# Batched deformable-convolution block with dense and gathered taps and channel attention

A Trainium2 kernel in raw Bass, and a series of changes to it. Each change is traced through the code, then its result is given.

The kernel runs 16 images through a software pipeline: every engine but Pool walks 24 slots per period, working on image n while it prepares image n + 1 and finishes image n - 1. Three of the nine deformable taps are dense: `row_tile` on PE makes row sums in `ps_r`, `weigh_tile` on the Vector engine multiplies them by column hats in place in `col_hat`, and `fold_dense` on PE accumulates them into `ps_y`. The other six taps are gathered from a DRAM table by the Pool queue, weighed on the Vector engine, turned and folded into the same `ps_y`. The SP queue refills the three `col_hat` buffers from `coord_table`. Counting semaphores such as `rows_made`, `tile_weighed` and `dense_folded` order the engines, and a `Chain` orders dependent instructions within one engine.

## The inputs

The reference program's inputs, by name, type and shape:

~~~text
x: float32 [16, 32, 64, 64]
L0_conv_weight: float32 [32, 32, 6, 6]
L0_conv_bias: float32 [32]
L1_conv_offset_w: float32 [18, 32, 3, 3]
L1_conv_offset_b: float32 [18]
L1_conv_prelu_a: float32 [1]
L1_conv_dconv_w: float32 [32, 4, 3, 3]
L1_conv_dconv_b: float32 [32]
L2_conv_conv_w: float32 [4, 32, 32, 3, 3]
L2_conv_ds_w: float32 [32, 32, 1, 1]
L2_conv_bn_gamma: float32 [5, 32]
L2_conv_bn_beta: float32 [5, 32]
L2_conv_bn_mean: float32 [5, 32]
L2_conv_bn_var: float32 [5, 32]
L3_conv_W_conv: float32 [32, 32, 3, 3]
L3_conv_b_conv: float32 [32]
L3_conv_W_edge: float32 [32, 32]
L3_conv_W_att1: float32 [4, 32]
L3_conv_b_att1: float32 [4]
L3_conv_W_att2: float32 [32, 4]
L3_conv_b_att2: float32 [32]
~~~

## The kernel

This version passes the check below. Parts that the changes do not touch are left out, as marked.

~~~python
from contextlib import ExitStack
import concourse.bass as bass
from concourse import mybir
F32 = mybir.dt.float32
BF16 = mybir.dt.bfloat16
I32 = mybir.dt.int32
ALU = mybir.AluOpType
ACT = mybir.ActivationFunctionType
AX = mybir.AxisListType
N, C, H, W = 16, 32, 64, 64
STRIPS = 4
P = STRIPS * C
RS = H // STRIPS
PIX = RS * W
HALF = PIX // 2
PR = RS + 2
TAPS = 9
CORNERS = 4
FREQ = 6
TR, TC = RS // 4, W // 4
NT = TR * TC
SUB = PIX // 128
Q = STRIPS * SUB
OFFC = 2 * TAPS
PARTS = 8
JB = Q // PARTS
IDX = 4
RING = 2 * JB
PATCH = CORNERS * C
CONVS = 4
DT = 3
GTAPS = TAPS - DT
CHUNKS = (GTAPS + 3) // 4
SLOTS = PARTS * DT
DSEL = DT * Q
ITEMS = DT * PARTS
XW = W + 1
XL = PR * XW + 2
XG = (H + 2) * XW
SHIFTS = 3
TAPC = SHIFTS * C
GW = 11
WIN = GW + 1
PAIRS = 3
WQ = 4
WT = WIN // WQ
ROWS = 2 * PAIRS + WIN
EPS = 1e-5
RELU_SCALE = 10.0 / 255.0
HT_SCALE = 10.0 / 127.0
MIN_SCALE = 2e-16
THETA = 0.7
ROUND = 12582912.0
BLOCKS = -(-(H * XW + W) // P)
TROWS = BLOCKS * P
PATCHES = [range(8 * i, min(8 * i + 8, BLOCKS)) for i in range(-(-BLOCKS // 8))]
NPATCH = len(PATCHES)
S_DVE = ["moments0", "spread0", "norm0"]
S_PE = ["mean0", "var0"]
S_ACT = ["std0"]
A_DVE = ["freqs", "inverse", "x1", "moments1", "spread1", "norm1", "offsets_read", "index", "selectors", "columns", "weights"]
A_PE = ([f"freq{a}" for a in range(FREQ)] + ["mean1", "var1", "offconva", "offconvb", "offsets"]
        + [f"patch{j}" for j in range(NPATCH)] + ["coords"])
A_ACT = ([f"freq{a}" for a in range(FREQ)] + ["conv", "std1", "offconva", "offconvb"]
         + [f"patch{j}" for j in range(NPATCH)] + ["coords", "hats"])
C_DVE = ["moments2", "spread2", "norm2", "relu0", "down", "relu1", "relu2", "x3", "moments3", "spread3", "norm3", "edges",
         "out"]
C_PE = ["mean2", "var2", "conv0a", "conv0b", "downa", "downb", "conv1a", "conv1b", "conv2a", "conv2b", "conv3a",
        "conv3b", "mean3", "var3", "edgea", "edgeb", "squeeze", "excite"]
LAST_READ = {8: "downb", 11: "conv1b", 14: "conv2b", 17: "conv3b", 23: "excite"}
C_ACT = ["std2", "conv0a", "conv0b", "downa", "downb", "conv1a", "conv1b", "conv2a", "conv2b", "conv3a", "conv3b",
         "std3", "edgea", "edgeb", "squeeze", "excite"]
V_BIAS0, V_BIASD, V_GAMMA, V_BETA, V_MEAN, V_VAR, V_BIAS3, V_ATT2 = 0, 1, 2, 7, 12, 17, 22, 23
NVEC = 24
def chunk_start(k):
    return min(4 * k, GTAPS - 4)
def dense_tap(e):
    return DT - 1 - e
def block_at(g, j):
    return j * PARTS + g
def live(n):
    return not isinstance(n, int) or 0 <= n < N
def live_s(n):
    return not isinstance(n, int) or 0 <= n <= N
def known_zero(n):
    return isinstance(n, int) and n == 0
class Events:
    def __init__(self, sem, names):
        self.sem, self.names = sem, names
    def at(self, n, name):
        return n * len(self.names) + self.names.index(name) + 1
class Chain:
    def __init__(self, eng, sem):
        self.eng, self.sem, self.n = eng, sem, 0
    def add(self, ins):
        self.n += 1
        ins.then_inc(self.sem, 1)
        return self.n
    def upto(self, n):
        self.eng.wait_ge(self.sem, n)
    def join(self):
        self.eng.wait_ge(self.sem, self.n)
    def step(self, ins):
        self.add(ins)
        self.join()
    def restart(self):
        if self.n:
            self.join()
            self.eng.sem_clear(self.sem)
            self.n = 0
def schedule(eng, chain, slot, prepare=None):
    def period(n):
        for s in range(SLOTS):
            slot(n, s)
    period(-2)
# ... lines 116 to 127 left out
def build(nc, x, w0, w1off, w1d, w2t, w2n, wds, w3t, w3e, watt1, watt2, vecs, off_bias, prelu_a, batt1, out):
    with ExitStack() as ctx:
        def sb(name, shape, dt=F32):
            return ctx.enter_context(nc.sbuf_tensor(name, shape, dt))
        def psum(name, shape):
            return ctx.enter_context(nc.psum_tensor(name, shape, F32))
        def sem(name):
            return ctx.enter_context(nc.semaphore(name))
        table = nc.dram_tensor("patch_table", [2 * TROWS, PATCH], F32).ap()
        coord_table = nc.dram_tensor("coord_table", [1 + 2 * ITEMS, ROWS * HALF], F32).ap()[1:, :]
        plane_act = nc.dram_tensor("plane_act", [C, XG + 2], BF16)
# ... lines 139 to 233 left out
        image_in = sem("image_in")
        coords_out = sem("coords_out")
        row_in_in = [sem(f"row_in_in{b}") for b in range(2)]
        col_hat_in = [sem(f"col_hat_in{b}") for b in range(3)]
        gathered = [sem(f"gathered{j}") for j in range(RING)]
        idx_placed = sem("idx_placed")
        weighted = sem("weighted")
        image_ready = sem("image_ready")
        row_in_read = sem("row_in_read")
        select_made = sem("select_made")
        rows_made = sem("rows_made")
        tile_weighed = sem("tile_weighed")
        dense_folded = sem("dense_folded")
        turned = sem("turned")
        copied = sem("copied")
        folded = sem("folded")
        conv_saved = sem("conv_saved")
        x2_ready = sem("x2_ready")
        t_flat, v_flat = wino[:, 0], wino[:, 1]
        wino_t = t_flat.rearrange("p (a b) -> p a b", a=FREQ)
        wino_v = v_flat.rearrange("p (a r b c) -> p a r b c", a=FREQ, r=TR, b=FREQ)
        wino_m = v_flat.rearrange("p (a x) -> p a x", a=FREQ)
        c_flat = wino_c[:].rearrange("p r b c -> p (r b c)")
        wino_y = c_flat[:, 0:16 * NT].rearrange("p (w r t) -> p w r t", w=4, r=4)
        taps_a = wino[:].rearrange("p a b -> p (a b)")[0:TAPC, 0:XG]
# ... lines 259 to 271 left out
        def strip_rows(t):
            return t[:, 1:1 + PR * XW].rearrange("p (r w) -> p r w", w=XW)
        rows_a, rows_c = strip_rows(xn_a), strip_rows(xn_c)
        inner_a, inner_c, inner_act = (strip_rows(t)[:, 1:RS + 1, 0:W] for t in (xn_a, xn_c, act_c))
        def tap_rows(t):
            return t.rearrange("p (r w) -> p r w", w=XW)
        taps_c_rows = tap_rows(taps_c[:])
        taps_act = taps_c[:].bitcast(BF16)[:, 0:XG]
        def rows(t):
            return t.rearrange("p (r w) -> p r w", w=W)
# ... lines 282 to 284 left out
        def raw_part(n):
            nonlocal o
            o += n
            return raw[:, o - n:o]
# ... lines 289 to 300 left out
        def copies(dst, src, ks):
            for k in ks:
                dx, s = divmod(k, STRIPS)
                lo = 1 + XW + s * RS * XW if s > 0 else dx
                hi = 1 + XW + (s + 1) * RS * XW if s < STRIPS - 1 else dx + XG
                yield dst[dx * C:(dx + 1) * C, lo - dx:hi - dx], src[s * C:(s + 1) * C, lo - s * RS * XW:hi - s * RS * XW]
        def first_image(n):
            return known_zero(n)
        def last_image(n):
            return isinstance(n, int) and n == N - 1
        n_weight_dmas = 0
        block = ctx.enter_context(nc.Block())
        @block.sync
        def _(sp):
# ... lines 315 to 318 left out
            def load_x(n):
                for s in range(STRIPS):
                    sp.dma_start(x0[s * C:(s + 1) * C, :],
                                 x[bass.ds(n, 1), :, s * RS:(s + 1) * RS, :].rearrange("n c r w -> (n c) (r w)")
                                 ).then_inc(x_in, 16)
            def halo(t, done):
                sp.dma_start(t[C:P, 0, 0:W], t[0:P - C, RS, 0:W]).then_inc(done, 16)
                sp.dma_start(t[0:P - C, RS + 1, 0:W], t[C:P, 1, 0:W]).then_inc(done, 16)
            def copy_taps(dst, src, done, shared):
                for to, frm in copies(dst, src, range(0, SHIFTS * STRIPS, 2 if shared else 1)):
                    sp.dma_start(to, frm).then_inc(done, 16)
            def store_plane(dst, src, done):
                for s in range(STRIPS):
                    sp.dma_start(dst.ap()[:, 1 + XW + s * RS * XW:1 + XW + (s + 1) * RS * XW],
                                 src[s * C:(s + 1) * C, 1 + XW:1 + XW + RS * XW]).then_inc(done, 16)
            def load_taps(dst, plane, done):
                for dx in range(SHIFTS):
                    sp.dma_start(dst[dx * C:(dx + 1) * C, :], plane.ap()[:, dx:dx + XG]).then_inc(done, 16)
# ... lines 337 to 350 left out
                        sp.dma_start(dst[s * C:(s + 1) * C, :], src).then_inc(weights_in, 16)
                for s in range(STRIPS):
                    sp.dma_start(w_att2[:, s * C:(s + 1) * C], watt2).then_inc(weights_in, 16)
                sp.dma_start(b_att1[:], batt1).then_inc(weights_in, 16)
                sp.dma_start(raw_dense, w1d[:, None, :].to_broadcast([C, WQ, TAPS * 4])).then_inc(weights_in, 16)
                sp.dma_start(raw_2t[0:TAPC, :], w2t).then_inc(weights_in, 16)
                sp.dma_start(raw_3t[0:TAPC, :], w3t).then_inc(weights_in, 16)
            n_weight_dmas = STRIPS * (len(later) + 1) + 4
            def load_cols(n, s):
                g, e = divmod(s, DT)
                part = coord_table[bass.ds((n % 2) * ITEMS + (dense_tap(e) * PARTS + g), 1), 2 * PAIRS * HALF:]
                if not known_zero(n) or s >= 3:
                    sp.wait_ge(dense_folded, (n * SLOTS + s - 2) * WT)
                if s == 0:
                    sp.wait_ge(coords_out, n * COORDS_OUT + COORDS_OUT)
                sp.dma_start(col_hat[s % 3][:].rearrange("p t x -> p (t x)"),
                             part.rearrange("o (w x) -> o w x", w=WQ).to_broadcast([C, WQ, WT * HALF])
                             ).then_inc(col_hat_in[s % 3], 16)
            def load_image(n):
                sp.wait_ge(table_out, (n + 1) * TABLE_OUT)
                for m in range(PAIRS):
                    for h in range(2):
                        src = table[bass.ds((n % 2) * TROWS + GW * (2 * m + h), H * XW), 0:2 * C]
                        sp.dma_start(image_next[h:P:2, m * WIN * C:(m + 1) * WIN * C].rearrange(
                            "p (u f) -> p u f", f=2 * C), src.rearrange("(y w) f -> y w f", w=XW)[:, 0:WIN:2]
                                     ).then_inc(image_in, 16)
            def store_patches(n, r):
                lo, hi = PATCHES[2 * r][0], PATCHES[-1 if r else 1][-1] + 1
                to = table[bass.ds((n % 2) * TROWS, TROWS), :].rearrange("(q p) f -> p q f", p=P)
                sp.wait_ge(a_act.sem, a_act.at(n, f"patch{NPATCH - 1 if r else 1}"))
                sp.dma_start(to[:, lo:hi, 0:2 * C], stage[:, lo:hi]).then_inc(table_out, 16)
                sp.dma_start(to[0:P - XW, lo:hi, 2 * C:], stage[XW:P, lo:hi]).then_inc(table_out, 16)
                lo = max(lo, 1)
                sp.dma_start(to[P - XW:P, lo - 1:hi - 1, 2 * C:], stage[0:XW, lo:hi]).then_inc(table_out, 16)
            def first(n, s):
                if s == 22:
                    sp.wait_ge(s_dve.sem, s_dve.at(n, "norm0"))
                    halo(rows_a, halo_a)
            def a(n, s):
# ... lines 390 to 403 left out
                if s == 21:
                    sp.wait_ge(a_act.sem, a_act.at(n, "hats"))
                    to = coord_table[bass.ds((n % 2) * ITEMS, ITEMS), :].rearrange("i (r j p) -> j i r p", r=ROWS, j=JB)
                    for j in range(JB):
                        sp.dma_start(to[j], coords_t[j * ITEMS:(j + 1) * ITEMS]).then_inc(coords_out, 16)
                if s == 22:
                    load_image(n)
# ... lines 411 to 451 left out
        def _(pool):
# ... lines 453 to 480 left out
            with pool.Fori(0, N) as n:
                with pool.Fori(0, PARTS // IDX) as quad:
                    pool.wait_ge(table_out, (n + 1) * TABLE_OUT)
                    for h in range(IDX):
                        pool.wait_ge(idx_placed, n * PARTS + quad * IDX + (h + 1))
                        for j in range(JB):
                            pool.wait_ge(weighted, freed)
                            pool.reg_add(freed, freed, 1)
                            for k in range(GTAPS):
                                i = j * GTAPS + k
                                nc.gpsimd.indirect_dma_start(
                                    out=ring[j][:, h % 2, k, :], out_offset=None, in_=table,
                                    in_offset=bass.IndirectOffsetOnAxis(ap=idx_part[:, h, i:i + 1], axis=0),
                                ).then_inc(gathered[(h % 2) * JB + j], 16)
        @block.scalar
        def _(act):
# ... lines 497 to 506 left out
            def prepare_rest():
                act.wait_ge(prep_pe, 1)
                nc.scalar.copy(w_down[:], ps_c[:, 0, 0:P]).then_inc(prep_act, 1)
            def place(n, g):
                if not known_zero(n) or g >= IDX:
                    act.wait_ge(weighted, (n * PARTS + g - 3) * JB + RING)
                nc.scalar.copy(idx_part[:, g % IDX, :].rearrange("p (j k) -> p j k", k=GTAPS),
                               idx_next[:].rearrange("p (j g k) -> p g j k", g=PARTS, k=GTAPS)[:, g]
                               ).then_inc(idx_placed, 1)
            def load_rows(n, s):
                g, e = divmod(s, DT)
                part = coord_table[bass.ds((n % 2) * ITEMS + (dense_tap(e) * PARTS + g), 1), 0:2 * PAIRS * HALF]
                if not known_zero(n) or s >= 2:
                    act.wait_ge(row_in_read, n * SLOTS + s - 1)
                if s == 0:
                    act.wait_ge(coords_out, n * COORDS_OUT + COORDS_OUT)
                nc.scalar.dma_start(row_in[s % 2][:].rearrange("p m x -> p (m x)"),
                                    part.rearrange("o (h x) -> o h x", h=2).to_broadcast([H, 2, PAIRS * HALF])
                                    ).then_inc(row_in_in[s % 2], 16)
            def make_select(n, s):
                u = n * SLOTS + s
                act.wait_ge(row_in_in[s % 2], (n * (SLOTS // 2) + s // 2 + 1) * 16)
                if not known_zero(n) or s >= 2:
                    act.wait_ge(rows_made, (u - 1) * WT)
                sel = select[s % 2][:]
                nc.scalar.activation(sel, row_in[s % 2][:], ACT.Abs, bias=minus_row[:]).then_inc(row_in_read, 1)
                act.wait_ge(row_in_read, u + 1)
                nc.scalar.activation(sel, sel, ACT.Relu, bias=one_col[:], scale=-1.0).then_inc(select_made, 1)
            def place_image(n, ts):
                act.wait_ge(image_in, n * (16 * 2 * PAIRS) + 16 * 2 * PAIRS)
                new = image_next.rearrange("p (m t w c) -> p m t c w", m=PAIRS, t=WT, w=WQ)
                for t in ts:
                    if not known_zero(n):
                        act.wait_ge(rows_made, n * (SLOTS * WT) - (WT - 1 - t))
                    nc.scalar.copy(image[:, :, t].rearrange("p m (c w) -> p m c w", w=WQ), new[:, :, t]).then_inc(image_ready, 1)
            def turn(n, g, k):
                part = n * PARTS + g
                act.wait_ge(turned, part * CHUNKS + (k + 1))
                if not known_zero(n) or g > 0:
                    act.wait_ge(folded, (part - 1) * CHUNKS + (k + 1))
                nc.scalar.copy(samples[:, k, :], ps_t[:]).then_inc(copied, 1)
            def save_conv(n, g):
                part = n * PARTS + g
                if g == 0 and not known_zero(n):
                    act.wait_ge(x2_ready, n)
                act.wait_ge(folded, (part + 1) * CHUNKS)
                nc.scalar.activation(conv_out[:, g * P:(g + 1) * P], ps_y[:], ACT.Identity,
                                     bias=vec[:, V_BIASD:V_BIASD + 1]).then_inc(conv_saved, 1)
            def std(e_pe, e_act, n, which, mv, ps):
                act.wait_ge(e_pe.sem, e_pe.at(n, "var" + which))
                nc.scalar.activation(mv[:, 4:5], ps[:, 0, 1:2], ACT.Sqrt, bias=eps_col[:]).then_inc(e_act.sem, 1)
            def freq(n, f):
                act.wait_ge(a_pe.sem, a_pe.at(n, f"freq{f}"))
                nc.scalar.copy(wino_m[:, f, :], ps_a[:, f % 2, 0:FREQ * NT]).then_inc(a_act.sem, 1)
            def first_conv(n):
                act.wait_ge(a_dve.sem, a_dve.at(n, "inverse"))
                dst = x1_next[:].rearrange("p (t r c w) -> p w r t c", t=TR, r=4, c=TC, w=4)
                src = wino_y.rearrange("p w r (t c) -> p w r t c", c=TC)
                for y in range(4):
# ... lines 566 to 568 left out
                    if y < 3:
                        chain.add(ins)
                ins.then_inc(a_act.sem, 1)
            def offsets(n):
                for h in range(2):
                    act.wait_ge(a_pe.sem, a_pe.at(n, "offconv" + "ab"[h]))
                    nc.scalar.activation(off_rows[:, h * HALF:(h + 1) * HALF], ps_a[:, h], ACT.Identity,
                                         bias=offb[:]).then_inc(a_act.sem, 1)
            def patches(n, js):
                for j in js:
# ... lines 579 to 582 left out
                    nc.scalar.copy(stage[:, qs[0]:qs[-1] + 1].rearrange("p q f -> p (q f)"),
                                   ps_a[:, j % 2, 0:len(qs) * 2 * C]).then_inc(a_act.sem, 1)
            def affine(n, name, i):
                for h in range(2):
                    act.wait_ge(c_pe.sem, c_pe.at(n, name + "ab"[h]))
                    nc.scalar.activation(t_c[:, h * HALF:(h + 1) * HALF] if i < 4 else t_d[:, h * HALF:(h + 1) * HALF],
                                         ps_c[:, h], ACT.Identity, bias=bn_bias[:, i:i + 1],
                                         scale=bn_scale[:, i:i + 1]).then_inc(c_act.sem, 1)
            def a_early(n, s):
# ... lines 592 to 595 left out
                    offsets(n)
                if s == 17:
                    patches(n, (2, 3))
                if s == 18:
                    act.wait_ge(a_dve.sem, a_dve.at(n, "index"))
                    place(n, 0)
                    place(n, 1)
                if s == 21:
                    act.wait_ge(a_dve.sem, a_dve.at(n, "columns"))
                    cols = coords_t[:, 2 * PAIRS:]
                    chain.step(nc.scalar.activation(cols, cols, ACT.Abs))
                    nc.scalar.activation(cols, cols, ACT.Relu, bias=one_col[0:DSEL], scale=-1.0).then_inc(a_act.sem, 1)
            def c_early(n, s):
                if s == 6:
                    act.wait_ge(out_stored, (n + 1) * (16 * STRIPS))
                    affine(n, "conv0", 0)
                if s == 7:
                    affine(n, "down", 4)
                if s in (9, 12, 15):
                    i = (s - 6) // 3
                    affine(n, f"conv{i}", i)
                if s == 19:
                    std(c_pe, c_act, n, "3", mv_c, ps_c)
                if s == 22:
                    for h in range(2):
                        act.wait_ge(c_pe.sem, c_pe.at(n, "edge" + "ab"[h]))
                        nc.scalar.activation(t_c[:, h * HALF:(h + 1) * HALF], ps_c[:, h], ACT.Identity, bias=bias3[:],
                                             accum_out=pool_c[:, h:h + 1]).then_inc(c_act.sem, 1)
                if s == 23:
                    act.wait_ge(c_pe.sem, c_pe.at(n, "excite"))
                    nc.scalar.activation(attn[:], ps_c[:, 1, 0:1], ACT.Sigmoid, bias=vec[:, V_ATT2:V_ATT2 + 1]
                                         ).then_inc(c_act.sem, 1)
            def first_late(n, s):
                if s == 21:
                    std(s_pe, s_act, n, "0", mv_s, ps_a)
            def a_late(n, s):
                if s == 9:
                    first_conv(n)
                if s == 11:
                    std(a_pe, a_act, n, "1", mv_a, ps_a)
                if s == 16:
                    patches(n, (0, 1))
                if s == 17:
                    patches(n, (4,))
                if s == 19:
                    act.wait_ge(a_pe.sem, a_pe.at(n, "coords"))
                    nc.scalar.copy(turned_in.rearrange("p d s -> p (d s)"), ps_a[0:DSEL, 0, 0:3 * P]).then_inc(a_act.sem, 1)
            def c_late(n, s):
                if s == 2:
                    std(c_pe, c_act, n, "2", mv_c, ps_c)
                if s == 22:
                    act.wait_ge(c_pe.sem, c_pe.at(n, "squeeze"))
                    nc.scalar.activation(hidden[:], ps_c[0:4, 0, 0:1], ACT.Relu, bias=b_att1[:],
                                         scale=1.0 / (H * W)).then_inc(c_act.sem, 1)
            def share_copies(dst, src, done):
                for to, frm in copies(dst, src, range(1, SHIFTS * STRIPS, 2)):
                    nc.scalar.dma_start(to, frm).then_inc(done, 16)
            def a_copies(n, s):
                if s == 12:
                    act.wait_ge(a_dve.sem, a_dve.at(n, "norm1"))
                    share_copies(taps_a, xn_a, taps_a_in)
            def c_copies(n, s):
                if s in (3, 19):
                    act.wait_ge(c_dve.sem, c_dve.at(n, "norm2" if s == 3 else "norm3"))
                    share_copies(taps_c[:], xn_c, taps_c_in)
                if s in (6, 9, 12):
                    act.wait_ge(c_dve.sem, c_dve.at(n, f"relu{(s - 6) // 3}"))
                    share_copies(taps_act, act_c, taps_act_in)
            def rows_ahead(n, s):
                if live(n + (s + 2) // SLOTS):
                    load_rows(n + (s + 2) // SLOTS, (s + 2) % SLOTS)
            def slot(n, s):
                g, e = divmod(s, DT)
                before = (n, g - 1) if g > 0 else (n - 1, PARTS - 1)
                if s == 0 and live(n):
                    place_image(n, (2,))
                if s != SLOTS - 2:
                    rows_ahead(n, s)
                if live(n + 1):
                    a_early(n + 1, s)
                if live(n - 1):
                    c_early(n - 1, s)
                if live(n + (s + 1) // SLOTS):
                    make_select(n + (s + 1) // SLOTS, (s + 1) % SLOTS)
                if e == 0 and live(n) and g < PARTS - 2:
                    place(n, g + 2)
                if e == 0 and live(before[0]):
                    save_conv(*before)
                if e == DT - 1 and live(n):
                    turn(n, g, 0)
                if s == SLOTS - 1 and live(n + 1):
                    place_image(n + 1, (0, 1))
                if e == DT - 1 and live(n):
                    turn(n, g, 1)
                if live_s(n + 2):
                    first_late(n + 2, s)
                if live(n + 1):
                    a_late(n + 1, s)
                if live(n - 1):
                    c_late(n - 1, s)
                if first_image(n + 1):
                    a_copies(n + 1, s)
                if last_image(n - 1):
                    c_copies(n - 1, s)
                if s == SLOTS - 2:
                    rows_ahead(n, s)
            schedule(act, chain, slot, prepare_rest)
        @block.vector
        def _(dve):
            v = nc.vector
            chain = Chain(dve, dve_chain)
            v.memset(w_freq[:], 0.0).then_inc(prep_dve, 1)
            chain.add(v.memset(w_off[:], 0.0))
            v.memset(offb[:], 0.0).then_inc(prep_dve, 1)
            v.memset(attn[:], 0.0).then_inc(weighted, RING)
# ... lines 711 to 773 left out
            def moments(x_t, bn, mv, signal):
                for h in range(2):
                    chain.add(v.bn_stats(bn[:, h, :], x_t[:, h * HALF:(h + 1) * HALF]))
                chain.join()
                v.bn_aggr(mv[:, 0:2], bn[:].rearrange("p h s -> p (h s)")).then_inc(signal, 1)
# ... lines 779 to 785 left out
            def normalise(inner, x_t, mv, n, which, e_dve, e_act):
                dve.wait_ge(e_act.sem, e_act.at(n, "std" + which))
                chain.step(v.reciprocal(mv[:, 5:6], mv[:, 4:5]))
                v.tensor_scalar(inner, rows(x_t[:]), mv[:, 2:3], mv[:, 5:6], ALU.subtract, ALU.mult
                                ).then_inc(e_dve.sem, 1)
            stt = v.scalar_tensor_tensor
            def temps(n, inner):
                return [wino_t[:, i, 0:n].rearrange("p (a b) -> p a b", b=inner) for i in range(6)]
            def terms(d, t, half):
# ... lines 795 to 798 left out
                else:
                    chain.add(v.tensor_tensor(t[3], d[3], d[1], ALU.subtract))
                    chain.add(stt(t[4], d[0], 4.0, d[4], ALU.mult, ALU.add))
                    chain.add(stt(t[5], d[1], 4.0, d[5], ALU.mult, ALU.add))
            def sums(d, t, to, half):
                chain.join()
                if half == 0:
# ... lines 806 to 808 left out
                else:
# ... lines 810 to 812 left out
                    return stt(to[5], d[3], -5.0, t[5], ALU.mult, ALU.add)
            def inverse_head(m, t, to, half):
                chain.join()
                if half == 0:
# ... lines 817 to 819 left out
                else:
# ... lines 821 to 823 left out
                    chain.add(stt(to[1], t[3], 2.0, t[1], ALU.mult, ALU.add))
            def inverse_tail(m, t, to):
                chain.join()
                chain.add(stt(to[2], t[2], 4.0, t[0], ALU.mult, ALU.add))
                chain.add(stt(t[5], t[3], 8.0, t[1], ALU.mult, ALU.add))
                chain.join()
                chain.step(v.tensor_tensor(to[0], t[4], t[2], ALU.add))
                return v.tensor_tensor(to[3], t[5], m[5], ALU.add)
# ... lines 832 to 842 left out
            def a(n, s, q):
# ... lines 844 to 856 left out
                if at == (0, 1):
                    dve.wait_ge(halo_a, n * 32 + 32)
                    dve.wait_ge(s_dve.sem, s_dve.at(n, "norm0"))
                    if not known_zero(n):
                        dve.wait_ge(image_ready, n * WT)
                        dve.wait_ge(a_pe.sem, a_pe.at(n - 1, "coords"))
                        dve.wait_ge(coords_out, n * COORDS_OUT)
                    terms(cols, col_temps, 0)
                if at == (1, 1):
# ... lines 866 to 879 left out
                if at == (7, 0):
                    dve.wait_ge(a_act.sem, a_act.at(n, f"freq{FREQ - 1}"))
                    inverse_head(m, temps(FREQ * NT, NT), z, 0)
                if at == (7, 1):
# ... lines 884 to 891 left out
                if at == (10, 0):
                    dve.wait_ge(a_act.sem, a_act.at(n, "conv"))
                    v.tensor_tensor(x1_next[:], x1_next[:], x0[:], ALU.add).then_inc(a_dve.sem, 1)
                if at == (10, 1):
# ... lines 896 to 962 left out
                if at == (20, 0):
                    dve.wait_ge(a_act.sem, a_act.at(n, "coords"))
                    for h in range(2):
                        for m_ in range(PAIRS):
# ... lines 967 to 1004 left out
            def add_conv(n):
                dve.wait_ge(conv_saved, (n + 1) * PARTS)
                if not known_zero(n):
                    dve.wait_ge(c_dve.sem, c_dve.at(n - 1, "out"))
                v.tensor_tensor(x2[:], conv_out[:], x1_cur[:], ALU.add).then_inc(x2_ready, 1)
            def weigh_tile(n, s, t):
                tile = (n * SLOTS + s) * WT + t
                if t == 0:
                    dve.wait_ge(col_hat_in[s % 3], (n * (SLOTS // 3) + s // 3 + 1) * 16)
                dve.wait_ge(rows_made, tile + 1)
                hat_t = col_hat[s % 3][:, t]
                v.tensor_tensor(hat_t, ps_r[:, (s + t) % 2], hat_t, ALU.mult).then_inc(tile_weighed, 1)
            def gathered_tile(g, j):
                return ring[j][:, g % 2]
            def weigh_corners(n, g, j):
                dve.wait_ge(gathered[(g % 2) * JB + j], n * (16 * GTAPS * (PARTS // 2)) + (g // 2 + 1) * 16 * GTAPS)
                corners = gathered_tile(g, j).rearrange("p k (m c) -> p k m c", c=C)
                by_corner = w_part[:, j, :, :, None].to_broadcast([P, GTAPS, CORNERS, C])
                chain.add(v.tensor_tensor(lower.rearrange("p k (m c) -> p k m c", c=C), corners[:, :, 2:],
                                          by_corner[:, :, 2:], ALU.mult))
                return chain.add(v.tensor_tensor(corners[:, :, 0:2], corners[:, :, 0:2], by_corner[:, :, 0:2], ALU.mult))
            def add_rows(g, j):
                upper = gathered_tile(g, j)[:, :, 0:2 * C]
                return chain.add(v.tensor_tensor(upper, upper, lower, ALU.add))
            def take_weights(g):
                return chain.add(v.tensor_copy(w_part, w_cur[:].rearrange("p (j g) k m -> p g j k m", g=PARTS)[:, g]))
            def add_columns(n, g, j):
                part, tile = n * PARTS + g, gathered_tile(g, j)
                if not known_zero(n) or g >= 2:
                    dve.wait_ge(turned, (part - 1) * CHUNKS)
                v.tensor_tensor(values[:, g % 2, j], tile[:, :, 0:C], tile[:, :, C:2 * C], ALU.add
                                ).then_inc(weighted, 1)
            summed = [0]
            def gathered_block(n, s, q):
                g, e = divmod(s, DT)
                m, h = (n, g + 1) if g < PARTS - 1 else (n + 1, 0)
                if e == 0 and live(n):
                    if q == 0:
                        if s > 0:
                            chain.upto(summed[0])
                        add_columns(n, g, 1)
                        summed[0] = weigh_corners(n, g, 2)
                    if q == 1:
                        chain.upto(summed[0])
                        chain.upto(add_rows(g, 2))
                        add_columns(n, g, 2)
                    if q == 2:
                        summed[0] = weigh_corners(n, g, 3)
                if e == 1 and live(n):
                    if q == 0:
                        chain.upto(summed[0])
                        summed[0] = add_rows(g, 3)
                    if q == 1:
                        chain.upto(summed[0])
                        add_columns(n, g, 3)
                if e == 2 and live(m):
                    if q == 0:
                        if s == SLOTS - 1:
                            dve.wait_ge(a_dve.sem, a_dve.at(m, "weights"))
                        chain.upto(take_weights(h))
                        summed[0] = weigh_corners(m, h, 0)
                    if q == 1:
                        chain.upto(summed[0])
                        chain.upto(add_rows(h, 0))
                        add_columns(m, h, 0)
                    if q == 2:
                        chain.upto(weigh_corners(m, h, 1))
                        summed[0] = add_rows(h, 1)
            M = ROUND
            def to_relu(dst, state, tmp):
                chain.step(v.tensor_scalar(tmp, state, HT_SCALE / RELU_SCALE, M, ALU.mult, ALU.add))
                return v.tensor_scalar(dst, rows(tmp), M, None, ALU.subtract)
            def rounded_plus(dst, t, rest):
                chain.step(v.tensor_scalar(t, t, M, M + 127.0, ALU.add, ALU.min))
                chain.add(stt(dst, t, M - 127.0, rest, ALU.max, ALU.subtract))
# ... lines 1080 to 1158 left out
                if at == (21, 2):
                    chain.join()
                    stt(td_, td_, -1.0, td_, ALU.mult, ALU.max).then_inc(c_dve.sem, 1)
                if at == (23, 1):
                    dve.wait_ge(c_act.sem, c_act.at(n, "excite"))
                    stt(y_out, tc_, attn[:], x3, ALU.mult, ALU.add).then_inc(c_dve.sem, 1)
            def slot(n, s):
                if s == SLOTS - 1 and first_image(n + 1):
                    prepare_rest()
                for q in range(WT):
                    if live(n):
                        weigh_tile(n, s, q)
                    gathered_block(n, s, q)
                    if (s, q) == (1, 2) and live(n):
                        if not known_zero(n):
                            dve.wait_ge(x2_ready, n)
                        chain.step(v.tensor_copy(x1_cur[:], x1_next[:]))
                    if live(n - 1):
                        c(n - 1, s, q)
                    if live(n + 1):
                        a(n + 1, s, q)
                    if live_s(n + 2):
                        first(n + 2, s, q)
            dve.wait_ge(off_in, 16)
            chain.step(v.tensor_copy(w_off[:, :, 0:OFFC], raw_off[0:TAPC, :].rearrange("p (k o) -> p k o", o=OFFC)))
# ... lines 1184 to 1190 left out
        def _(pe):
# ... lines 1192 to 1194 left out
            def prepare_rest():
                pe.wait_ge(prep_dve, PREP_DVE)
                nc.tensor.transpose(ps_c[:, 0, 0:P], down_nat, ident[:]).then_inc(prep_pe, 1)
                pe.wait_ge(prep_act, STRIPS + 2)
            def mean(e_dve, e_pe, n, which, mv, ps):
                pe.wait_ge(e_dve.sem, e_dve.at(n, "moments" + which))
                mm(ps[:, 0, 0:1], same_channel[:], mv[:, 0:1], start=True, stop=True).then_inc(e_pe.sem, 1)
            def var(e_dve, e_pe, n, which, mv, ps):
                pe.wait_ge(e_dve.sem, e_dve.at(n, "spread" + which))
                mm(ps[:, 0, 1:2], same_channel[:], mv[:, 3:4], start=True, stop=True).then_inc(e_pe.sem, 1)
            def flat_w(w, k):
                return w[:, k].rearrange("p s c -> p (s c)")
            def first(n, s, q):
                if (s, q) == (20, 0):
                    if not known_zero(n):
                        pe.wait_ge(a_act.sem, a_act.at(n - 1, "coords"))
                    mean(s_dve, s_pe, n, "0", mv_s, ps_a)
                if (s, q) == (21, 1):
                    var(s_dve, s_pe, n, "0", mv_s, ps_a)
            def a(n, s, q):
                at = (s, q)
                if s in (4, 5, 6) and q == 2:
                    if s == 4:
                        pe.wait_ge(a_dve.sem, a_dve.at(n, "freqs"))
                    for f in range(2 * (s - 4), 2 * (s - 3)):
                        if f >= 2:
                            pe.wait_ge(a_act.sem, a_act.at(n, f"freq{f - 2}"))
                        for b_ in range(FREQ):
                            ins = mm(ps_a[:, f % 2, b_ * NT:(b_ + 1) * NT], flat_w(w_freq, f * FREQ + b_),
# ... lines 1224 to 1234 left out
                if at == (15, 1):
                    pe.wait_ge(a_act.sem, a_act.at(n, "offconvb"))
                    for j in range(SUB):
                        ins = nc.tensor.transpose(ps_a[:, j // 4, (j % 4) * P:(j % 4 + 1) * P],
                                                  off_rows[:, j * P:(j + 1) * P], ident[:])
                    ins.then_inc(a_pe.sem, 1)
                if at in ((16, 0), (16, 2), (17, 1)):
                    for j in {(16, 0): (0, 1), (16, 2): (2, 3), (17, 1): (4,)}[at]:
# ... lines 1243 to 1245 left out
                        elif j >= 2:
                            pe.wait_ge(a_act.sem, a_act.at(n, f"patch{j - 2}"))
                            pe.sem_inc(bank_free, 1)
                        patch(n, j)
                if at == (19, 1):
                    pe.wait_ge(a_act.sem, a_act.at(n, f"patch{NPATCH - 1}"))
                    pe.wait_ge(a_dve.sem, a_dve.at(n, "selectors"))
                    for d in range(3):
# ... lines 1254 to 1256 left out
            def patch(n, j):
                for i, q in enumerate(PATCHES[j]):
                    ins = nc.tensor.transpose(ps_a[:, j % 2, i * 2 * C:(i + 1) * 2 * C],
                                              taps_a[0:2 * C, 1 + XW + q * P:1 + XW + (q + 1) * P], ident[0:2 * C, 0:2 * C])
                ins.then_inc(a_pe.sem, 1)
# ... lines 1262 to 1268 left out
            def row_tile(n, s, t):
                tile = (n * SLOTS + s) * WT + t
                if t == 0:
                    pe.wait_ge(select_made, n * SLOTS + s + 1)
                if s == 0:
                    pe.wait_ge(image_ready, n * WT + (t + 1))
                if not known_zero(n) or s > 0 or t == 2:
                    pe.wait_ge(tile_weighed, tile - 1)
                for m in range(PAIRS):
                    ins = mm(ps_r[:, (s + t) % 2], image[:, m, t], select[s % 2][:, m], start=(m == 0),
                             stop=(m == PAIRS - 1))
                ins.then_inc(rows_made, 1)
            def fold_dense(n, s):
                g, e = divmod(s, DT)
                if e == 0 and (not known_zero(n) or g > 0):
                    pe.wait_ge(conv_saved, n * PARTS + g)
                for t in range(WT):
                    pe.wait_ge(tile_weighed, (n * SLOTS + s) * WT + t + 1)
                    for j in range(JB):
                        ins = mm(ps_y[j * C:(j + 1) * C, :],
                                 w_dense[:, DT - 1 - e].rearrange("p g o -> p (g o)"),
                                 col_hat[s % 3][:, t, j * P:(j + 1) * P], start=(e == 0 and t == 0), stop=False)
                    ins.then_inc(dense_folded, 1)
            def turn(n, g, k):
                part = n * PARTS + g
                if k == 0:
                    pe.wait_ge(weighted, part * JB + (RING + JB))
                    if not known_zero(n) or g > 0:
                        pe.wait_ge(copied, part * CHUNKS)
                else:
                    pe.wait_ge(copied, part * CHUNKS + k)
                for j in range(JB):
                    ins = nc.tensor.transpose(ps_t[:, j * P:(j + 1) * P],
                                              values[:, g % 2, j, chunk_start(k):chunk_start(k) + 4].rearrange("p k c -> p (k c)"), ident[:])
                ins.then_inc(turned, 1)
            def fold(n, g, k):
                pe.wait_ge(copied, (n * PARTS + g) * CHUNKS + (k + 1))
                for j in range(JB):
                    ins = mm(ps_y[j * C:(j + 1) * C, :],
                             w_dconv[:, k].rearrange("p g o -> p (g o)"), samples[:, k, j * P:(j + 1) * P], start=False,
                             stop=(k == CHUNKS - 1))
                ins.then_inc(folded, 1)
            def second_bank(n, s):
                if live(n + 1):
                    pe.wait_ge(copied, ((n + 1) * PARTS + s // DT) * CHUNKS + CHUNKS)
            def c(n, s, q):
                at = (s, q)
# ... lines 1316 to 1331 left out
                if at in ((8, 2), (11, 2), (14, 2)):
                    i = (s - 5) // 3
                    pe.wait_ge(c_act.sem, c_act.at(n, "downb" if i == 1 else f"conv{i - 1}b"))
                    pe.wait_ge(c_dve.sem, c_dve.at(n, f"relu{i - 1}"))
                    pe.wait_ge(taps_act_in, n * ((CONVS - 1) * TAPS_IN) + (COPIES_IN if last_image(n) else TAPS_IN) * i)
                    for h in range(2):
                        if h == 1:
# ... lines 1339 to 1344 left out
                if at == (21, 2):
# ... lines 1346 to 1350 left out
                    for h in range(2):
                        mm(ps_c[:, h], w_edge[:].rearrange("p s c -> p (s c)"), t_d[:, h * HALF:(h + 1) * HALF],
                           start=False, stop=True).then_inc(c_pe.sem, 1)
                if at == (22, 1):
                    pe.wait_ge(c_act.sem, c_act.at(n, "edgeb"))
                    mm(ps_c[0:4, 0, 0:1], w_att1[:], pool_c[:, 0:1], start=True, stop=False)
                    mm(ps_c[0:4, 0, 0:1], w_att1[:], pool_c[:, 1:2], start=False, stop=True).then_inc(c_pe.sem, 1)
                if at == (22, 2):
                    pe.wait_ge(c_act.sem, c_act.at(n, "squeeze"))
                    mm(ps_c[:, 1, 0:1], w_att2[:], hidden[:], start=True, stop=True).then_inc(c_pe.sem, 1)
            def slot(n, s):
                g, e = divmod(s, DT)
# ... lines 1363 to 1388 left out
PREP_DVE = 3
PLANE_OUT = STRIPS * 16
TAPS_IN = SHIFTS * 16
COPIES_IN = SHIFTS * STRIPS * 16
COORDS_OUT = JB * 16
TABLE_OUT = 6 * 16
_IN = ["x", "w0", "w1off", "w1d", "w2t", "w2n", "wds", "w3t", "w3e", "watt1", "watt2", "vecs", "off_bias", "prelu_a",
       "batt1"]
def kernel(x, L0_conv_weight, L0_conv_bias, L1_conv_offset_w, L1_conv_offset_b, L1_conv_prelu_a, L1_conv_dconv_w,
# ... lines 1398 to 1425 left out
    args = [nc.dram_tensor(k, host[k].shape, F32, kind="ExternalInput").ap() for k in _IN]
    out = nc.dram_tensor("out", [N, C, H, W], F32, kind="ExternalOutput").ap()
# ... lines 1428 to 1431 left out
~~~

## The check

Each version is built for the chip and then run in the instruction-level simulator with its race detector on. The run must end, and the outputs must be finite and agree with the reference within bounds. A version can fail by a data race (a PSUM bank conflict among them), a semaphore race, a deadlock, NaN or inf, wrong values, a read of memory that it has not written, or a refusal by the build. The simulator fills memory that was never written with NaN and refuses most reads of bytes that still belong to an earlier tile.

## Change 1, to the kernel above

~~~diff
--- before.py
+++ after.py
@@ -243,6 +243,7 @@
         select_made = sem("select_made")
         rows_made = sem("rows_made")
         tile_weighed = sem("tile_weighed")
+        tiles_summed = sem("tiles_summed")
         dense_folded = sem("dense_folded")
         turned = sem("turned")
         copied = sem("copied")
@@ -360,7 +361,7 @@
                 g, e = divmod(s, DT)
                 part = coord_table[bass.ds((n % 2) * ITEMS + (dense_tap(e) * PARTS + g), 1), 2 * PAIRS * HALF:]
                 if not known_zero(n) or s >= 3:
-                    sp.wait_ge(dense_folded, (n * SLOTS + s - 2) * WT)
+                    sp.wait_ge(dense_folded, n * SLOTS + s - 2)
                 if s == 0:
                     sp.wait_ge(coords_out, n * COORDS_OUT + COORDS_OUT)
                 sp.dma_start(col_hat[s % 3][:].rearrange("p t x -> p (t x)"),
@@ -1014,6 +1015,16 @@
                 dve.wait_ge(rows_made, tile + 1)
                 hat_t = col_hat[s % 3][:, t]
                 v.tensor_tensor(hat_t, ps_r[:, (s + t) % 2], hat_t, ALU.mult).then_inc(tile_weighed, 1)
+            def sum_tiles(n, s, t):
+                hats = col_hat[s % 3]
+                if t == 1:
+                    dve.wait_ge(tile_weighed, (n * SLOTS + s) * WT + 2)
+                    tiles_added[0] = chain.add(v.tensor_tensor(hats[:, 0], hats[:, 0], hats[:, 1], ALU.add))
+                else:
+                    dve.wait_ge(tile_weighed, (n * SLOTS + s) * WT + WT)
+                    chain.upto(tiles_added[0])
+                    v.tensor_tensor(hats[:, 0], hats[:, 0], hats[:, 2], ALU.add).then_inc(tiles_summed, 1)
+            tiles_added = [0]
             def gathered_tile(g, j):
                 return ring[j][:, g % 2]
             def weigh_corners(n, g, j):
@@ -1168,6 +1179,11 @@
                 for q in range(WT):
                     if live(n):
                         weigh_tile(n, s, q)
+                    before = (n, s - 1) if s > 0 else (n - 1, SLOTS - 1)
+                    if q == 0 and live(before[0]):
+                        sum_tiles(*before, 2)
+                    if q == WT - 1 and live(n):
+                        sum_tiles(n, s, 1)
                     gathered_block(n, s, q)
                     if (s, q) == (1, 2) and live(n):
                         if not known_zero(n):
@@ -1282,13 +1298,11 @@
                 g, e = divmod(s, DT)
                 if e == 0 and (not known_zero(n) or g > 0):
                     pe.wait_ge(conv_saved, n * PARTS + g)
-                for t in range(WT):
-                    pe.wait_ge(tile_weighed, (n * SLOTS + s) * WT + t + 1)
-                    for j in range(JB):
-                        ins = mm(ps_y[j * C:(j + 1) * C, :],
-                                 w_dense[:, DT - 1 - e].rearrange("p g o -> p (g o)"),
-                                 col_hat[s % 3][:, t, j * P:(j + 1) * P], start=(e == 0 and t == 0), stop=False)
-                    ins.then_inc(dense_folded, 1)
+                pe.wait_ge(tiles_summed, n * SLOTS + s + 1)
+                for j in range(JB):
+                    ins = mm(ps_y[j * C:(j + 1) * C, :], w_dense[:, DT - 1 - e].rearrange("p g o -> p (g o)"),
+                             col_hat[s % 3][:, 0, j * P:(j + 1) * P], start=(e == 0), stop=False)
+                ins.then_inc(dense_folded, 1)
             def turn(n, g, k):
                 part = n * PARTS + g
                 if k == 0:
~~~

The change adds the three weighed tiles of each slot together on the Vector engine in `sum_tiles`, so that `fold_dense` makes one pass per slot and `dense_folded` counts slots. Two things are to be checked: whether the wait in `load_cols` frees a `col_hat` buffer only after its last reader, and whether `tiles_added[0]` belongs to the current count of `chain` wherever `sum_tiles` waits for it.

`load_cols(n, s)` waits for `dense_folded` at `n * SLOTS + s - 2`. `fold_dense` gives one increment per slot, on the last of its `JB` = 4 matmuls, so that count means that slot s - 3, the earlier user of `col_hat[s % 3]`, has been folded. Its matmuls waited for `tiles_summed`, raised when the second addition completes. The buffer is free.

`tiles_added[0]` is a Python number. `live` admits an `n` that is no int, so one text of a period serves several images, and its fixed counts need `Chain.restart` between periods: join, `sem_clear`, `self.n = 0`. `gathered_block` respects this and waits for the old `summed[0]` only `if s > 0:`.

`sum_tiles(*before, 2)` at s = 0 does not. In period 1 it waits for the count of slot 23 of image 0 on a semaphore that stands at 0. `weigh_tile` ahead of it adds nothing to the chain, and all later additions stand behind it in a queue that is strict FIFO (the Trainium skill, "PSUM — Partial Sum Buffer"). `tiles_summed` stays at 23, `fold_dense(0, 23)` waits for 24, and the kernel deadlocks.

Verdict: it deadlocks.

Result: the version deadlocked.

~~~text
DeadlockException: Deadlock detected!
simulate(): machine quiescent with 23 timeline(s) still parked — deadlock:
  Core 0: DVE waits for an instruction of its own.
  The program has branches, so an instruction said to be still to come may never run.
  Core 0: DVE is stuck at I-4082 (TensorTensor, kernel.py:1026): dve_chain (Sem107) is 0 and must be >= 228. DVE I-4094 (TensorTensor, kernel.py:1034) would add 1, but comes 4 instructions after this wait, on the same engine; 460 more instructions would add to it.
  Core 0: ACT is stuck at I-1790 (Activation, kernel.py:554): folded (Sem160) is 14 and must be >= 16. PE I-7023 (Matmult, kernel.py:1321) would add 1, but comes 8 instructions after I-7007, where PE is stuck; 33 more instructions would add to it.
  Core 0: PE is stuck at I-7007 (Matmult, kernel.py:1303): tiles_summed 
~~~

## Change 2, to the kernel above

~~~diff
--- before.py
+++ after.py
@@ -243,6 +243,7 @@
         select_made = sem("select_made")
         rows_made = sem("rows_made")
         tile_weighed = sem("tile_weighed")
+        tiles_summed = sem("tiles_summed")
         dense_folded = sem("dense_folded")
         turned = sem("turned")
         copied = sem("copied")
@@ -360,7 +361,7 @@
                 g, e = divmod(s, DT)
                 part = coord_table[bass.ds((n % 2) * ITEMS + (dense_tap(e) * PARTS + g), 1), 2 * PAIRS * HALF:]
                 if not known_zero(n) or s >= 3:
-                    sp.wait_ge(dense_folded, (n * SLOTS + s - 2) * WT)
+                    sp.wait_ge(dense_folded, n * SLOTS + s - 2)
                 if s == 0:
                     sp.wait_ge(coords_out, n * COORDS_OUT + COORDS_OUT)
                 sp.dma_start(col_hat[s % 3][:].rearrange("p t x -> p (t x)"),
@@ -1014,6 +1015,16 @@
                 dve.wait_ge(rows_made, tile + 1)
                 hat_t = col_hat[s % 3][:, t]
                 v.tensor_tensor(hat_t, ps_r[:, (s + t) % 2], hat_t, ALU.mult).then_inc(tile_weighed, 1)
+            def sum_tiles(n, s, t):
+                hats = col_hat[s % 3]
+                if t == 1:
+                    dve.wait_ge(tile_weighed, (n * SLOTS + s) * WT + 2)
+                    tiles_added[0] = chain.add(v.tensor_tensor(hats[:, 0], hats[:, 0], hats[:, 1], ALU.add))
+                else:
+                    dve.wait_ge(tile_weighed, (n * SLOTS + s) * WT + WT)
+                    chain.upto(tiles_added[0])
+                    v.tensor_tensor(hats[:, 0], hats[:, 0], hats[:, 2], ALU.add).then_inc(tiles_summed, 1)
+            tiles_added = [0]
             def gathered_tile(g, j):
                 return ring[j][:, g % 2]
             def weigh_corners(n, g, j):
@@ -1168,6 +1179,11 @@
                 for q in range(WT):
                     if live(n):
                         weigh_tile(n, s, q)
+                    before = (n, s - 1) if s > 0 else (n - 1, SLOTS - 1)
+                    if q == 0 and live(before[0]):
+                        sum_tiles(*before, 2)
+                    if q == WT - 1 and live(n):
+                        sum_tiles(n, s, 1)
                     gathered_block(n, s, q)
                     if (s, q) == (1, 2) and live(n):
                         if not known_zero(n):
~~~

The change adds `sum_tiles`, which sums each slot's weighed tiles into tile 0 of `col_hat`, and makes `load_cols` wait for `dense_folded` by slots, while `fold_dense` keeps its text. Two things are to be checked: whether the matmuls of `fold_dense` and the in-place additions of `sum_tiles` are ordered on `col_hat`, and whether the new `dense_folded` count means that the buffer has been fully read.

`fold_dense` waits for `tile_weighed` of tile t and reads `col_hat[s % 3][:, t]`, for t = 0, 1, 2. `sum_tiles(n, s, 1)` runs at q = 2 of the same slot, waits for two weighed tiles and writes `hats[:, 0]`. The Vector engine raises that count itself. Its wait on PE there is `rows_made`, raised by `row_tile`. Since `fold_dense` also waits for tile 2, `row_tile` of tile 2 stands ahead of it on PE, so `rows_made` at 3 says nothing of the fold. In slot 0 the addition overwrites tile 0 of `col_hat[0]` with nothing holding it until the matmuls have read it: a data race.

`fold_dense` adds `WT` = 3 to `dense_folded` per slot. `load_cols(0, 3)` waits for 1, which covers tile 0 of slot 0 and leaves tiles 1 and 2 open to being overwritten unread. This second fault comes later, because the load needs the matmuls of tile 0 finished and the addition needs none. A third, the wait at s = 0 for a chain count of the previous period, is an image away.

Verdict: it fails with a data race.

Result: the version failed with a data race.

~~~text
RaceCondition: Single-core race (core 0)
WRITE(col_hat0) without proper synchronization with prior op READ(col_hat0) which is PE instruction #124, but this WRITE is only synchronized with PE instructions through #120.
Prior Instruction I-6274 :  PE Matmult wait:S[tile_weighed]>=1 out=[dt.float32@ps_y_set:[[128, 32], [1, 128]]] in=[dt.float32@col_hat0_set:[[1536, 128], [1, 128]], dt.float32@w_dense_set+64:[[96, 128], [1, 32]]] start_tensor_calc=True stop_tensor_calc=False tile_size=(128, 32) tile_position=(0, 0) 
Current Instruction I-3330 : DVE TensorTensor wait:S[tile_weighed]>=2 out=[dt.float32@col_hat0_set:[[1536, 128], [1, 512]]] in=[dt.float32@col_hat0_set:[[1536, 128], [1, 512]], dt.float32@col_hat0_set+512:[[1536, 128], [1, 512]]] op=AluOpType.add  update:S[dve_chain]++1
~~~

## Change 3, to the kernel above

~~~diff
--- before.py
+++ after.py
@@ -243,6 +243,7 @@
         select_made = sem("select_made")
         rows_made = sem("rows_made")
         tile_weighed = sem("tile_weighed")
+        tiles_summed = sem("tiles_summed")
         dense_folded = sem("dense_folded")
         turned = sem("turned")
         copied = sem("copied")
@@ -1014,6 +1015,17 @@
                 dve.wait_ge(rows_made, tile + 1)
                 hat_t = col_hat[s % 3][:, t]
                 v.tensor_tensor(hat_t, ps_r[:, (s + t) % 2], hat_t, ALU.mult).then_inc(tile_weighed, 1)
+            def sum_tiles(n, s, t):
+                hats = col_hat[s % 3]
+                if t == 1:
+                    dve.wait_ge(tile_weighed, (n * SLOTS + s) * WT + 2)
+                    tiles_added[0] = chain.add(v.tensor_tensor(hats[:, 0], hats[:, 0], hats[:, 1], ALU.add))
+                else:
+                    dve.wait_ge(tile_weighed, (n * SLOTS + s) * WT + WT)
+                    if s < SLOTS - 1:
+                        chain.upto(tiles_added[0])
+                    v.tensor_tensor(hats[:, 0], hats[:, 0], hats[:, 2], ALU.add).then_inc(tiles_summed, 1)
+            tiles_added = [0]
             def gathered_tile(g, j):
                 return ring[j][:, g % 2]
             def weigh_corners(n, g, j):
@@ -1168,6 +1180,11 @@
                 for q in range(WT):
                     if live(n):
                         weigh_tile(n, s, q)
+                    before = (n, s - 1) if s > 0 else (n - 1, SLOTS - 1)
+                    if q == 0 and live(before[0]):
+                        sum_tiles(*before, 2)
+                    if q == WT - 1 and live(n):
+                        sum_tiles(n, s, 1)
                     gathered_block(n, s, q)
                     if (s, q) == (1, 2) and live(n):
                         if not known_zero(n):
@@ -1282,13 +1299,11 @@
                 g, e = divmod(s, DT)
                 if e == 0 and (not known_zero(n) or g > 0):
                     pe.wait_ge(conv_saved, n * PARTS + g)
-                for t in range(WT):
-                    pe.wait_ge(tile_weighed, (n * SLOTS + s) * WT + t + 1)
-                    for j in range(JB):
-                        ins = mm(ps_y[j * C:(j + 1) * C, :],
-                                 w_dense[:, DT - 1 - e].rearrange("p g o -> p (g o)"),
-                                 col_hat[s % 3][:, t, j * P:(j + 1) * P], start=(e == 0 and t == 0), stop=False)
-                    ins.then_inc(dense_folded, 1)
+                pe.wait_ge(tiles_summed, n * SLOTS + s + 1)
+                for j in range(JB):
+                    ins = mm(ps_y[j * C:(j + 1) * C, :], w_dense[:, DT - 1 - e].rearrange("p g o -> p (g o)"),
+                             col_hat[s % 3][:, 0, j * P:(j + 1) * P], start=(e == 0), stop=False)
+                ins.then_inc(dense_folded, 1)
             def turn(n, g, k):
                 part = n * PARTS + g
                 if k == 0:
~~~

The change sums each slot's weighed tiles in `sum_tiles` on the Vector engine and lets `fold_dense` make one pass and one increment of `dense_folded` per slot. Two things are to be checked: whether the count of `dense_folded` that `load_cols` waits for is reached before the load is needed, and whether the second addition of the last slot finds the first one complete without `chain.upto`.

`load_cols(n, s)` keeps its wait for `dense_folded` at `(n * SLOTS + s - 2) * WT`, with `WT` = 3, while `fold_dense` now has one `then_inc(dense_folded, 1)` per slot. For n = 0 and s = 3 the wait is for 3, so slots 0, 1 and 2 must all be folded before `col_hat[0]` is refilled.

`fold_dense(0, 2)` waits for `tiles_summed` at 3. The third increment comes from `sum_tiles(0, 2, 2)`, which the Vector engine's `slot` calls at s = 3, q = 0, behind `weigh_tile(0, 3, 0)`. With t = 0 that call waits for `col_hat_in[0]` at (3 // 3 + 1) * 16 = 32. The load of slot 0 gave 16, and the other 16 come from `load_cols(0, 3)`. The load waits for the fold, the fold for the sum, the sum stands behind the weighing, and the weighing waits for the load.

The last slot is never reached. Its second addition falls in the next period, and `Chain.restart` joins the chain before clearing it, so that place holds. The kernel deadlocks in slot 3 of image 0.

Verdict: it deadlocks.

Result: the version deadlocked.

~~~text
DeadlockException: Deadlock detected!
simulate(): machine quiescent with 41 timeline(s) still parked — deadlock:
  core 0 I-1337: parked on SemWait { wait: SyncWait { sync_type: semaphore, id: 150, ant_name: Some("weighted"), wait_mode: sem_ge_reg, wait_value: None, wait_reg: Some("Pool_freed") }, receive_overhead_ns: 8 }
  core 0 I-148: parked on SemWait { wait: SyncWait { sync_type: semaphore, id: 157, ant_name: Some("dense_folded"), wait_mode: sem_ge_imm, wait_value: Some(3), wait_reg: None }, receive_overhead_ns: 0 }
  core 0 I-1515: parked on SemWait { wait: SyncWait { sync_type: semaphore, id: 160, ant_name: Some("folded"), wait_mode: sem_ge_imm, wait_value: Some(2), wait_reg: None }, receive_overhead_ns: 8 }
[cut]
~~~
